# Ordering the reuse of the split-embedding buffer in a hand-synchronised DLRM tower kernel with half-batch loops and staged gathers

A Trainium2 kernel in raw Bass, reviewed for correctness before it was run.

## The reference

~~~python
import numpy as np
import jax
import jax.numpy as jnp
def _softmax(x, axis=-1):
    return jax.nn.softmax(x, axis=axis)
def _gelu(x):
    return jax.nn.gelu(x, approximate=True)
def _silu(x):
    return jax.nn.silu(x)
def _sigmoid(x):
    return jax.nn.sigmoid(x)
def _layernorm(x, axis=-1, eps=1e-05):
    m = jnp.mean(x, axis=axis, keepdims=True)
    v = jnp.var(x, axis=axis, keepdims=True)
    return (x - m) / jnp.sqrt(v + eps)
def _scatter_add(tgt, idx, src, axis=0):
    return tgt.at[idx].add(src)
def _segment_sum(src, seg, n):
    return jax.ops.segment_sum(src, seg, n)
kernel_name = 'mk_dlrm_tower_d1_rec_r8_782db6'
def setup_inputs(seed: int=0):
    np.random.seed(seed)
    _w = jnp.asarray
    def _rec_inputs():
        import jax
        import jax.numpy as jnp
        _tk = jax.random.key(seed)
        dense_ctx = jax.random.normal(jax.random.fold_in(_tk, 190), (2048, 16), jnp.float32)
        ids = jnp.stack([jax.random.randint(jax.random.fold_in(_tk, 200 + f), (2048,), 0, v, jnp.int32) for f, v in enumerate([125000, 1000, 1000, 1250, 12500, 1000, 1250, 12500, 1250, 1000, 12500, 1250, 125000, 125000, 12500, 12500, 1000, 12500, 1000, 1250, 1000, 12500, 12500, 1250, 1000, 1250, 1000, 1000, 1000, 1250, 1000, 1250])], axis=1)
        tbl_0 = 0.05 * jax.random.normal(jax.random.fold_in(_tk, 500 + 0), (125000, 64), jnp.float32)
        tbl_1 = 0.05 * jax.random.normal(jax.random.fold_in(_tk, 500 + 1), (1000, 64), jnp.float32)
        tbl_2 = 0.05 * jax.random.normal(jax.random.fold_in(_tk, 500 + 2), (1000, 64), jnp.float32)
        tbl_3 = 0.05 * jax.random.normal(jax.random.fold_in(_tk, 500 + 3), (1250, 64), jnp.float32)
        tbl_4 = 0.05 * jax.random.normal(jax.random.fold_in(_tk, 500 + 4), (12500, 64), jnp.float32)
        tbl_5 = 0.05 * jax.random.normal(jax.random.fold_in(_tk, 500 + 5), (1000, 64), jnp.float32)
        tbl_6 = 0.05 * jax.random.normal(jax.random.fold_in(_tk, 500 + 6), (1250, 64), jnp.float32)
        tbl_7 = 0.05 * jax.random.normal(jax.random.fold_in(_tk, 500 + 7), (12500, 64), jnp.float32)
        tbl_8 = 0.05 * jax.random.normal(jax.random.fold_in(_tk, 500 + 8), (1250, 64), jnp.float32)
        tbl_9 = 0.05 * jax.random.normal(jax.random.fold_in(_tk, 500 + 9), (1000, 64), jnp.float32)
        tbl_10 = 0.05 * jax.random.normal(jax.random.fold_in(_tk, 500 + 10), (12500, 64), jnp.float32)
        tbl_11 = 0.05 * jax.random.normal(jax.random.fold_in(_tk, 500 + 11), (1250, 64), jnp.float32)
        tbl_12 = 0.05 * jax.random.normal(jax.random.fold_in(_tk, 500 + 12), (125000, 64), jnp.float32)
        tbl_13 = 0.05 * jax.random.normal(jax.random.fold_in(_tk, 500 + 13), (125000, 64), jnp.float32)
        tbl_14 = 0.05 * jax.random.normal(jax.random.fold_in(_tk, 500 + 14), (12500, 64), jnp.float32)
        tbl_15 = 0.05 * jax.random.normal(jax.random.fold_in(_tk, 500 + 15), (12500, 64), jnp.float32)
        tbl_16 = 0.05 * jax.random.normal(jax.random.fold_in(_tk, 500 + 16), (1000, 64), jnp.float32)
        tbl_17 = 0.05 * jax.random.normal(jax.random.fold_in(_tk, 500 + 17), (12500, 64), jnp.float32)
        tbl_18 = 0.05 * jax.random.normal(jax.random.fold_in(_tk, 500 + 18), (1000, 64), jnp.float32)
        tbl_19 = 0.05 * jax.random.normal(jax.random.fold_in(_tk, 500 + 19), (1250, 64), jnp.float32)
        tbl_20 = 0.05 * jax.random.normal(jax.random.fold_in(_tk, 500 + 20), (1000, 64), jnp.float32)
        tbl_21 = 0.05 * jax.random.normal(jax.random.fold_in(_tk, 500 + 21), (12500, 64), jnp.float32)
        tbl_22 = 0.05 * jax.random.normal(jax.random.fold_in(_tk, 500 + 22), (12500, 64), jnp.float32)
        tbl_23 = 0.05 * jax.random.normal(jax.random.fold_in(_tk, 500 + 23), (1250, 64), jnp.float32)
        tbl_24 = 0.05 * jax.random.normal(jax.random.fold_in(_tk, 500 + 24), (1000, 64), jnp.float32)
        tbl_25 = 0.05 * jax.random.normal(jax.random.fold_in(_tk, 500 + 25), (1250, 64), jnp.float32)
        tbl_26 = 0.05 * jax.random.normal(jax.random.fold_in(_tk, 500 + 26), (1000, 64), jnp.float32)
        tbl_27 = 0.05 * jax.random.normal(jax.random.fold_in(_tk, 500 + 27), (1000, 64), jnp.float32)
        tbl_28 = 0.05 * jax.random.normal(jax.random.fold_in(_tk, 500 + 28), (1000, 64), jnp.float32)
        tbl_29 = 0.05 * jax.random.normal(jax.random.fold_in(_tk, 500 + 29), (1250, 64), jnp.float32)
        tbl_30 = 0.05 * jax.random.normal(jax.random.fold_in(_tk, 500 + 30), (1000, 64), jnp.float32)
        tbl_31 = 0.05 * jax.random.normal(jax.random.fold_in(_tk, 500 + 31), (1250, 64), jnp.float32)
        _rk = jax.random.fold_in(_tk, 7)
        W_top1 = 0.0428746 * jax.random.normal(jax.random.fold_in(_tk, 801), (544, 512), jnp.float32)
        W_top2 = 0.0441942 * jax.random.normal(jax.random.fold_in(_tk, 802), (512, 256), jnp.float32)
        W_top3 = 0.0625 * jax.random.normal(jax.random.fold_in(_tk, 803), (256, 1), jnp.float32)
        b_top1 = jnp.zeros((512,), jnp.float32)
        b_top2 = jnp.zeros((256,), jnp.float32)
        return (dense_ctx, ids, tbl_0, tbl_1, tbl_2, tbl_3, tbl_4, tbl_5, tbl_6, tbl_7, tbl_8, tbl_9, tbl_10, tbl_11, tbl_12, tbl_13, tbl_14, tbl_15, tbl_16, tbl_17, tbl_18, tbl_19, tbl_20, tbl_21, tbl_22, tbl_23, tbl_24, tbl_25, tbl_26, tbl_27, tbl_28, tbl_29, tbl_30, tbl_31, W_top1, b_top1, W_top2, b_top2, W_top3)
    dense_ctx, ids, tbl_0, tbl_1, tbl_2, tbl_3, tbl_4, tbl_5, tbl_6, tbl_7, tbl_8, tbl_9, tbl_10, tbl_11, tbl_12, tbl_13, tbl_14, tbl_15, tbl_16, tbl_17, tbl_18, tbl_19, tbl_20, tbl_21, tbl_22, tbl_23, tbl_24, tbl_25, tbl_26, tbl_27, tbl_28, tbl_29, tbl_30, tbl_31, W_top1, b_top1, W_top2, b_top2, W_top3 = _rec_inputs()
    def _L0_rec_setup():
        import jax, jax.numpy as jnp
        import numpy as np
        B, F, D = (512, 32, 64)
        II, JJ = np.triu_indices(F, k=1)
        P = II.shape[0]
        key = jax.random.key(seed)
        kx, kk = jax.random.split(key)
        x = jax.random.normal(kx, (B, F, D), dtype=jnp.float32)
        kernels = jax.random.normal(kk, (P, D, D), dtype=jnp.float32) * 0.001
        return {'x': x, 'kernels': kernels}
    _L0_rec_all = _L0_rec_setup()
    _L0_rec_in = {k: v for k, v in _L0_rec_all.items() if k in ('kernels',)}
    del _L0_rec_all
    return {'dense_ctx': dense_ctx, 'ids': ids, 'tbl_0': tbl_0, 'tbl_1': tbl_1, 'tbl_2': tbl_2, 'tbl_3': tbl_3, 'tbl_4': tbl_4, 'tbl_5': tbl_5, 'tbl_6': tbl_6, 'tbl_7': tbl_7, 'tbl_8': tbl_8, 'tbl_9': tbl_9, 'tbl_10': tbl_10, 'tbl_11': tbl_11, 'tbl_12': tbl_12, 'tbl_13': tbl_13, 'tbl_14': tbl_14, 'tbl_15': tbl_15, 'tbl_16': tbl_16, 'tbl_17': tbl_17, 'tbl_18': tbl_18, 'tbl_19': tbl_19, 'tbl_20': tbl_20, 'tbl_21': tbl_21, 'tbl_22': tbl_22, 'tbl_23': tbl_23, 'tbl_24': tbl_24, 'tbl_25': tbl_25, 'tbl_26': tbl_26, 'tbl_27': tbl_27, 'tbl_28': tbl_28, 'tbl_29': tbl_29, 'tbl_30': tbl_30, 'tbl_31': tbl_31, 'W_top1': W_top1, 'b_top1': b_top1, 'W_top2': W_top2, 'b_top2': b_top2, 'W_top3': W_top3, 'L0_rec_kernels': _L0_rec_in['kernels']}
def reference(dense_ctx, ids, tbl_0, tbl_1, tbl_2, tbl_3, tbl_4, tbl_5, tbl_6, tbl_7, tbl_8, tbl_9, tbl_10, tbl_11, tbl_12, tbl_13, tbl_14, tbl_15, tbl_16, tbl_17, tbl_18, tbl_19, tbl_20, tbl_21, tbl_22, tbl_23, tbl_24, tbl_25, tbl_26, tbl_27, tbl_28, tbl_29, tbl_30, tbl_31, W_top1, b_top1, W_top2, b_top2, W_top3, L0_rec_kernels):
    import jax
    import jax.numpy as jnp
    def _L0_rec_ref(x, kernels):
        import jax, jax.numpy as jnp
        import numpy as np
        B, F, D = (512, 32, 64)
        II, JJ = np.triu_indices(F, k=1)
        P = II.shape[0]
        z = jnp.sum(x, axis=-1)
        xi = x[:, II, :]
        xj = x[:, JJ, :]
        outer = jnp.einsum('bpd,pde,bpe->bp', xi, kernels, xj)
        return jnp.concatenate([z, outer], axis=1)
    e = jnp.stack([tbl_0[ids[:, 0]], tbl_1[ids[:, 1]], tbl_2[ids[:, 2]], tbl_3[ids[:, 3]], tbl_4[ids[:, 4]], tbl_5[ids[:, 5]], tbl_6[ids[:, 6]], tbl_7[ids[:, 7]], tbl_8[ids[:, 8]], tbl_9[ids[:, 9]], tbl_10[ids[:, 10]], tbl_11[ids[:, 11]], tbl_12[ids[:, 12]], tbl_13[ids[:, 13]], tbl_14[ids[:, 14]], tbl_15[ids[:, 15]], tbl_16[ids[:, 16]], tbl_17[ids[:, 17]], tbl_18[ids[:, 18]], tbl_19[ids[:, 19]], tbl_20[ids[:, 20]], tbl_21[ids[:, 21]], tbl_22[ids[:, 22]], tbl_23[ids[:, 23]], tbl_24[ids[:, 24]], tbl_25[ids[:, 25]], tbl_26[ids[:, 26]], tbl_27[ids[:, 27]], tbl_28[ids[:, 28]], tbl_29[ids[:, 29]], tbl_30[ids[:, 30]], tbl_31[ids[:, 31]]], axis=1)
    z = _L0_rec_ref(e, L0_rec_kernels)
    z = z.reshape(z.shape[0], -1)
    h = jnp.concatenate([z, dense_ctx], axis=1)
    h = jnp.maximum(h @ W_top1 + b_top1, 0.0)
    h = jnp.maximum(h @ W_top2 + b_top2, 0.0)
    y = h @ W_top3
    return y
_drawn_inputs = setup_inputs
def setup_inputs(seed=0):
    import zlib
    import numpy as np
    out = dict(_drawn_inputs(seed))
    spreads = {'b_top1': (0.0, 0.1), 'b_top2': (0.0, 0.1)}
    factors = {'L0_rec_kernels': 64.0}
    for name, (base, spread) in spreads.items():
        noise = np.random.default_rng([zlib.crc32(name.encode()), seed]).standard_normal(out[name].shape)
        drawn = base * np.exp(spread * noise) if base else spread * noise
        out[name] = jnp.asarray(drawn.astype(out[name].dtype))
    for name, factor in factors.items():
        out[name] = (out[name] * factor).astype(out[name].dtype)
    return out
~~~

## The kernel before

This version failed with a data race:

~~~text
RaceCondition: Single-core race (core 0)
WRITE(x_split) without proper synchronization with prior op WRITE(x_split) which is Activation instruction #7, but this WRITE is only synchronized with Activation instructions through #5.
Prior Instruction I-2210 : ACT Activation wait:S[unit_done]>=R[Activation_tmp_2199] out=[dt.float32r@x_split_set:[[2048, 128], [1, 1024]]] in=[dt.float32@x_dup_set:[[4096, 128], [1, 1024]], 0, 1, 0] func=ActivationFunctionType.Copy  update:S[x_high_ready]++1
Current Instruction I-2221 : ACT Activation wait:S[unit_done]>=R[Activation_tmp_2199] out=[dt.float32r@x_split_set:[[2048, 128], [1, 1024]]] in=[dt.float32@x_dup_set+2048:[[4096, 128], [1, 1024]], 0, 1, 0] func=ActivationFunctionType.Copy  update:S[x_high_ready]++1
~~~

~~~python
from contextlib import ExitStack
import concourse.bass as bass
from concourse import mybir
B, F, D = 2048, 32, 64
DENSE, H1, H2 = 16, 512, 256
HALVES = 2
HB = B // HALVES
NB = 512
CH = HB // NB
TILES = HB // 128
STAGES = F // 2
START = 1
P = 128
def pair_index(i, j):
    return i * F - i * (i + 1) // 2 + j - i - 1
def make_slots():
    slots = []
    for s in range(F):
        i = F - 1 - s
        slots.append((s, None))
        slots += [(s, m) for m in range(F // 2 - 1, (i + 1) // 2 - 1, -1)]
    return slots
SLOTS = make_slots()
NS = len(SLOTS)
UNITS = [(s, m) for s, m in SLOTS if m is not None]
NU = len(UNITS)
UNIT_OF = {}
SLOT_OF = []
for _k, (_s, _m) in enumerate(SLOTS):
    if _m is not None:
        UNIT_OF[_k] = len(SLOT_OF)
        SLOT_OF.append(_k)
FIRST = [SLOTS.index((s, None)) for s in range(F)]
UNITS_UPTO = [sum(1 for s, _ in UNITS if s <= t) for t in range(F)]
BLOCK = 32
BLOCKS = NS // BLOCK
ZROWS = 2 * NS
ZIN = ZROWS + DENSE
KC = (ZIN + P - 1) // P
KLAST = ZIN - (KC - 1) * P
KB = 4
KBATCH = NU // KB
KLEAD = 2
REDUCES = NS // 2
NEXT = HALVES - 1
assert HALVES == 2
AHEAD = 2
STAGE_AT = {FIRST[2 * a - 1 - (2 if a >= 8 else 0)]: a for a in range(AHEAD, STAGES)}
NEXT_AT = {226: 0, 242: 1}
SPLIT_AT = [0] + [FIRST[s] + min(2, sum(1 for t, _ in UNITS if t == s)) for s in range(F - 1)]
def z_row(k, t):
    b, kk = divmod(k, BLOCK)
    return b * 2 * BLOCK + (kk % 2) * BLOCK + 2 * (kk // 2) + t
def dlrm_tower(nc, ids, tables, kmat, dense_t, w1, b1, w2, b2, w3, out):
    fp32, fp32r, i32 = mybir.dt.float32, mybir.dt.float32r, mybir.dt.int32
    ALU = mybir.AluOpType
    ACT = mybir.ActivationFunctionType
    z_dram = nc.dram_tensor("z_scratch", (ZROWS, B), fp32).ap()
    ctx = ExitStack()
    with ctx:
        def sb(name, shape, dt=fp32):
            return ctx.enter_context(nc.sbuf_tensor(name, shape, dt))
        def pb(name, shape, dt=fp32):
            return ctx.enter_context(nc.psum_tensor(name, shape, dt))
        def sem(name):
            return ctx.enter_context(nc.semaphore(name))
        x_t = sb("x_t", [P, HALVES, STAGES, HB])
        idx = sb("idx", [P, F * TILES], i32)
        gathered = sb("gathered", [P, 2, TILES, 2, D])
        x_dup = sb("x_dup", [P, 4, HB])
        x_split = sb("x_split", [P, 2, HB], fp32r)
        k_raw = sb("k_raw", [P, 2, KB * P])
        k_high = sb("k_high", [P, 4, KB * P], fp32r)
        k_low = sb("k_low", [P, 4, KB * P], fp32r)
        prod = sb("prod", [P, 4, HB])
        z_out = sb("z_out", [P, 2, NB])
        ident = sb("ident", [P, P])
        sel = sb("sel", [P, 2 * BLOCK - 2])
        b1_sb = sb("b1_sb", [P, H1 // P])
        b2_sb = sb("b2_sb", [P, H2 // P])
        w3_sb = sb("w3_sb", [P, H2 // P])
        room = x_t[:, 0, :, :].rearrange("p a b -> p (a b)")
        at = [0]
        def take(n):
            at[0] += n
            assert at[0] <= STAGES * HB
            return room[:, at[0] - n:at[0]]
        w1_sb = take(KC * H1).rearrange("p (k n) -> p k n", k=KC)
        w2_sb = take(H1 // P * H2).rearrange("p (k n) -> p k n", k=H1 // P)
        z_sb = take(2 * KC * NB).rearrange("p (r k n) -> p r k n", r=2, k=KC)
        h1_sb = take(2 * (H1 // P) * NB).rearrange("p (r k n) -> p r k n", r=2, k=H1 // P)
        h2_sb = take(2 * (H2 // P) * NB).rearrange("p (r k n) -> p r k n", r=2, k=H2 // P)
        y_sb = gathered[0:1, :, :, :, :].rearrange("p a t f d -> p (a t f d)")[:, 0:B]
        m_ps = pb("m_ps", [P, 2, HB])
        acc = pb("acc", [P, 2, NB])
        tr = pb("tr", [P, CH, NB])
        consts_ready = sem("consts_ready")
        zeroed = sem("zeroed")
        sel_zeroed = sem("sel_zeroed")
        idx_loaded = sem("idx_loaded")
        stage_gathered = [sem(f"stage_gathered{r}") for r in range(2)]
        transposed = sem("transposed")
        xt_ready = sem("xt_ready")
        dup_loaded = [sem(f"dup_loaded{r}") for r in range(4)]
        x_high_ready = sem("x_high_ready")
        x_ready = sem("x_ready")
        k_loaded = [sem(f"k_loaded{r}") for r in range(2)]
        k_high_ready = sem("k_high_ready")
        k_ready = sem("k_ready")
        unit_done = sem("unit_done")
        prod_ready = sem("prod_ready")
        reduced = sem("reduced")
        z_ready = sem("z_ready")
        z_stored = [sem(f"z_stored{r}") for r in range(2)]
        small_loaded = sem("small_loaded")
        pool_turn = sem("pool_turn")
        dup_started = sem("dup_started")
        store_started = sem("store_started")
        weights_loaded = sem("weights_loaded")
        z_loaded = [sem(f"z_loaded{r}") for r in range(2)]
        h1_ready = sem("h1_ready")
        h2_ready = sem("h2_ready")
        y_summed = sem("y_summed")
        y_ready = sem("y_ready")
        y_stored = sem("y_stored")
        STAGE_INCS = (STAGES // 2) * 2 * TILES * 16
        MLP = B // NB
        STORES = [len(range(r, BLOCKS, 2)) for r in range(2)]
        h1_summed = sem("h1_summed")
        h2_summed = sem("h2_summed")
        def h1_ps(c, n):
            return m_ps[:, n // 2, (n % 2) * NB:(n % 2 + 1) * NB]
        def h2_ps(c, n):
            return acc[:, n, :]
        def y_ps(c):
            return tr[0:1, c % 2, :]
        block = ctx.enter_context(nc.Block())
        @block.gpsimd
        def _(pool):
            nc.gpsimd.memset(ident[:], 0.0).then_inc(zeroed, 1)
            pool.wait_ge(zeroed, 1)
            nc.gpsimd.affine_select(out=ident[:], in_=ident[:], compare_op=ALU.not_equal, fill=1.0,
                                    base=0, pattern=[[-1, P]], channel_multiplier=1).then_inc(consts_ready, 1)
            def load_ids(h, after):
                for r in range(2) if after else ():
                    pool.wait_ge(stage_gathered[r], h * STAGE_INCS)
                    pool.sem_inc(pool_turn, 1)
                pool.dma_start(idx[:], ids[h, :, :]).then_inc(idx_loaded, 16)
                pool.wait_ge(idx_loaded, 16 * h + 16)
                pool.sem_inc(pool_turn, 1)
            def gather(h, a, first=False):
                if not first:
                    pool.wait_ge(transposed, (h * STAGES + a - 1) * CH + START)
                    pool.sem_inc(pool_turn, 1)
                for t in range(TILES):
                    for f in range(2):
                        field = 2 * (STAGES - 1 - a) + f
                        col = (2 * a + f) * TILES + t
                        nc.gpsimd.indirect_dma_start(
                            out=gathered[:, a % 2, t, f, :], out_offset=None, in_=tables[field],
                            in_offset=bass.IndirectOffsetOnAxis(ap=idx[:, col:col + 1], axis=0),
                        ).then_inc(stage_gathered[a % 2], 16)
            load_ids(0, False)
            for a in range(AHEAD):
                gather(0, a, first=True)
            with pool.Fori(0, HALVES) as h:
                for a in range(AHEAD, STAGES):
                    gather(h, a)
                with pool.If(h < HALVES - 1):
                    load_ids(NEXT, True)
                    for a in range(AHEAD):
                        gather(NEXT, a)
        @block.sync
        def _(sp):
            sp.dma_start(b1_sb[:], b1).then_inc(small_loaded, 16)
            sp.dma_start(b2_sb[:], b2).then_inc(small_loaded, 16)
            sp.dma_start(w3_sb[:], w3).then_inc(small_loaded, 16)
            with sp.Fori(0, HALVES) as h:
                def load_k(kb):
                    sp.wait_ge(k_ready, h * KBATCH + (kb - 1 if kb >= 2 else 0) + START)
                    for half in range(2):
                        sp.dma_start(k_raw[half * D:half * D + D, kb % 2, :],
                                     kmat[:, kb * KB * P:(kb + 1) * KB * P]).then_inc(k_loaded[kb % 2], 16)
                def dup_x(s):
                    i = F - 1 - s
                    sp.wait_ge(x_ready, h * F + (s - 3 if s >= 4 else 0) + START)
                    sp.sem_inc(dup_started, 1)
                    sp.wait_ge(reduced, h * REDUCES + (FIRST[s - 4] // 2 + 1 if s >= 4 else 0) + START)
                    sp.sem_inc(dup_started, 1)
                    sp.wait_ge(xt_ready, h * (CH * STAGES) + CH * (s // 2 + 1) + START)
                    sp.sem_inc(dup_started, 1)
                    lo = (i % 2) * D
                    for half in range(2):
                        sp.dma_start(x_dup[half * D:half * D + D, s % 4, :],
                                     x_t[lo:lo + D, h, s // 2, :]).then_inc(dup_loaded[s % 4], 16)
                def store_z(b):
                    sp.wait_ge(z_ready, h * BLOCKS + b + 1 + START)
                    sp.sem_inc(store_started, 1)
                    for g in range(4):
                        row = b * 2 * BLOCK + (g // 2) * BLOCK
                        sp.dma_start(z_dram[row:row + BLOCK, bass.ds(h * HB + (g % 2) * NB, NB)],
                                     z_out[g * BLOCK:(g + 1) * BLOCK, b % 2, :]).then_inc(z_stored[b % 2], 16)
                for kb in range(KLEAD):
                    load_k(kb)
                for s in range(2 * AHEAD):
                    dup_x(s)
                for k in range(NS):
                    if k in STAGE_AT:
                        dup_x(2 * STAGE_AT[k])
                        dup_x(2 * STAGE_AT[k] + 1)
                    u = UNIT_OF.get(k)
                    if u is not None and u % KB == 0 and u // KB + KLEAD < KBATCH:
                        load_k(u // KB + KLEAD)
                    if k % BLOCK == 8 and k > BLOCK:
                        store_z(k // BLOCK - 1)
                store_z(BLOCKS - 1)
            sp.wait_ge(prod_ready, NU + START)
            sp.dma_start(w1_sb[:, 0:KC - 1, :], w1[0:(KC - 1) * P, :].rearrange("(k p) n -> p k n", p=P)).then_inc(weights_loaded, 16)
            sp.dma_start(w1_sb[0:KLAST, KC - 1, :], w1[(KC - 1) * P:ZIN, :]).then_inc(weights_loaded, 16)
            sp.dma_start(w2_sb, w2.rearrange("(k p) n -> p k n", p=P)).then_inc(weights_loaded, 16)
            for c in range(MLP):
                if c >= 2:
                    sp.wait_ge(h1_summed, (c - 1) * (H1 // P))
                cols = slice(c * NB, (c + 1) * NB)
                if c % CH == 0:
                    h = c // CH
                    for r in range(2):
                        sp.wait_ge(z_stored[r], START + (h + 1) * STORES[r] * 64)
                sp.dma_start(z_sb[:, c % 2, 0:KC - 1, :],
                             z_dram[0:(KC - 1) * P, cols].rearrange("(k p) n -> p k n", p=P)).then_inc(z_loaded[c % 2], 16)
                sp.dma_start(z_sb[0:KLAST - DENSE, c % 2, KC - 1, :], z_dram[(KC - 1) * P:ZROWS, cols]).then_inc(z_loaded[c % 2], 16)
                sp.dma_start(z_sb[KLAST - DENSE:KLAST, c % 2, KC - 1, :], dense_t[:, cols]).then_inc(z_loaded[c % 2], 16)
            sp.wait_ge(y_ready, MLP)
            sp.dma_start(out, y_sb).then_inc(y_stored, 16)
            sp.wait_ge(y_stored, 16)
        @block.scalar
        def _(act):
            for s_ in (xt_ready, x_high_ready, k_high_ready, z_ready, z_stored[0], z_stored[1]):
                act.sem_inc(s_, START)
            def keep_xt(h, a):
                for c in range(CH):
                    act.wait_ge(transposed, (h * STAGES + a) * CH + c + 1 + START)
                    nc.scalar.activation(x_t[:, h, a, c * NB:(c + 1) * NB], tr[:, c, :], ACT.Copy).then_inc(xt_ready, 1)
            for a in range(AHEAD):
                keep_xt(0, a)
            with act.Fori(0, HALVES) as h:
                def split_k(kb):
                    act.wait_ge(k_loaded[kb % 2], h * (32 * KBATCH // 2) + 32 * (kb // 2 + 1))
                    act.wait_ge(unit_done, h * NU + (KB * (kb - 3) if kb >= 4 else 0) + START)
                    nc.scalar.activation(k_high[:, kb % 4, :], k_raw[:, kb % 2, :], ACT.Copy).then_inc(k_high_ready, 1)
                def split_x(s):
                    act.wait_ge(dup_loaded[s % 4], h * (32 * F // 4) + 32 * (s // 4 + 1))
                    act.wait_ge(unit_done, h * NU + (UNITS_UPTO[s - 2] if s >= 2 else 0) + START)
                    nc.scalar.activation(x_split[:, s % 2, :], x_dup[:, s % 4, :], ACT.Copy).then_inc(x_high_ready, 1)
                def keep_z(b):
                    act.wait_ge(reduced, h * REDUCES + (b + 1) * BLOCK // 2 + START)
                    act.wait_ge(z_stored[b % 2], h * (64 * STORES[b % 2]) + 64 * (b // 2) + START)
                    nc.scalar.activation(z_out[:, b % 2, :], acc[:, b % 2, :], ACT.Copy).then_inc(z_ready, 1)
                for kb in range(KLEAD):
                    split_k(kb)
                for k in range(NS):
                    if k in STAGE_AT:
                        keep_xt(h, STAGE_AT[k])
                    if k in NEXT_AT:
                        with act.If(h < HALVES - 1):
                            keep_xt(NEXT, NEXT_AT[k])
                    u = UNIT_OF.get(k)
                    if u is not None and u % KB == 0 and u // KB + KLEAD < KBATCH:
                        split_k(u // KB + KLEAD)
                    for s in range(F):
                        if SPLIT_AT[s] == k:
                            split_x(s)
                    if k % BLOCK == 4 and k > BLOCK:
                        keep_z(k // BLOCK - 1)
                keep_z(BLOCKS - 1)
            act.wait_ge(small_loaded, 48)
            def keep_h1(c):
                if c >= 2:
                    act.wait_ge(h2_summed, (c - 1) * (H2 // P))
                for n in range(H1 // P):
                    act.wait_ge(h1_summed, c * (H1 // P) + n + 1)
                    last = nc.scalar.activation(h1_sb[:, c % 2, n, :], h1_ps(c, n), ACT.Relu,
                                                bias=b1_sb[:, n:n + 1])
                    last.then_inc(h1_ready, 1)
            def keep_h2(c):
                if c >= 2:
                    act.wait_ge(y_summed, c - 1)
                for n in range(H2 // P):
                    act.wait_ge(h2_summed, c * (H2 // P) + n + 1)
                    nc.scalar.activation(h2_sb[:, c % 2, n, :], h2_ps(c, n), ACT.Relu,
                                         bias=b2_sb[:, n:n + 1]).then_inc(h2_ready, 1)
            keep_h1(0)
            for c in range(MLP):
                if c + 1 < MLP:
                    keep_h1(c + 1)
                keep_h2(c)
        @block.vector
        def _(dve):
            for s_ in (x_ready, k_ready, prod_ready):
                dve.sem_inc(s_, START)
            nc.vector.memset(sel[:], 0.0).then_inc(sel_zeroed, 1)
            dve.wait_ge(sel_zeroed, 1)
            nc.vector.memset(sel[0:D, BLOCK - 2:BLOCK - 1], 1.0).then_inc(consts_ready, 1)
            nc.vector.memset(sel[D:P, BLOCK - 1:BLOCK], 1.0).then_inc(consts_ready, 1)
            with dve.Fori(0, HALVES) as h:
                def split_k(kb):
                    dve.wait_ge(k_high_ready, h * KBATCH + kb + 1 + START)
                    nc.vector.tensor_tensor(k_low[:, kb % 4, :], k_raw[:, kb % 2, :],
                                            k_high[:, kb % 4, :].bitcast(fp32), ALU.subtract).then_inc(k_ready, 1)
                def split_x(s):
                    dve.wait_ge(x_high_ready, h * F + s + 1 + START)
                    nc.vector.tensor_tensor(x_split[D:P, s % 2, :], x_dup[D:P, s % 4, :],
                                            x_split[D:P, s % 2, :].bitcast(fp32), ALU.subtract).then_inc(x_ready, 1)
                for kb in range(KLEAD):
                    split_k(kb)
                for k in range(NS):
                    u = UNIT_OF.get(k)
                    if u is not None:
                        m = SLOTS[k][1]
                        dve.wait_ge(unit_done, h * NU + u + 1 + START)
                        dve.wait_ge(reduced, h * REDUCES + (SLOT_OF[u - 4] // 2 + 1 if u >= 4 else 0) + START)
                        nc.vector.tensor_tensor(prod[:, u % 4, :], m_ps[:, u % 2, :],
                                                x_t[:, h, STAGES - 1 - m, :], ALU.mult).then_inc(prod_ready, 1)
                        if u % KB == 0 and u // KB + KLEAD < KBATCH:
                            split_k(u // KB + KLEAD)
                    for s in range(F):
                        if SPLIT_AT[s] == k:
                            split_x(s)
            for c in range(MLP):
                dve.wait_ge(y_summed, c + 1)
                nc.vector.tensor_copy(y_sb[0:1, c * NB:(c + 1) * NB], y_ps(c)).then_inc(y_ready, 1)
        @block.tensor
        def _(pe):
            for s_ in (transposed, unit_done, reduced):
                pe.sem_inc(s_, START)
            pe.wait_ge(consts_ready, 3)
            def transpose(h, a, first=False):
                pe.wait_ge(stage_gathered[a % 2], h * STAGE_INCS + (a // 2 + 1) * 2 * TILES * 16)
                for c in range(CH):
                    if not first:
                        pe.wait_ge(xt_ready, (h * STAGES + a - 1) * CH + c + 1 + START)
                    for t in range(NB // P):
                        last = nc.tensor.transpose(
                            tr[:, c, t * P:(t + 1) * P],
                            gathered[:, a % 2, c * (NB // P) + t, :, :].rearrange("p f d -> p (f d)"), ident[:])
                    last.then_inc(transposed, 1)
            for a in range(AHEAD):
                transpose(0, a, first=(a == 0))
            with pe.Fori(0, HALVES) as h:
                def multiply(k):
                    u, s = UNIT_OF[k], SLOTS[k][0]
                    if u % KB == 0:
                        pe.wait_ge(k_ready, h * KBATCH + u // KB + 1 + START)
                    if u == 0 or SLOTS[SLOT_OF[u - 1]][0] != s:
                        pe.wait_ge(x_ready, h * F + s + 1 + START)
                    pe.wait_ge(prod_ready, h * NU + (u - 1 if u >= 2 else 0) + START)
                    cols = slice((u % KB) * P, (u % KB + 1) * P)
                    for part, k_part in enumerate((k_high, k_low)):
                        for c in range(CH):
                            last = nc.tensor.matmul(m_ps[:, u % 2, c * NB:(c + 1) * NB], k_part[:, u // KB % 4, cols],
                                                    x_split[:, s % 2, c * NB:(c + 1) * NB],
                                                    start=(part == 0), stop=(part == 1))
                    last.then_inc(unit_done, 1)
                def reduce(t):
                    b, q = divmod(t, BLOCK // 2)
                    if q == 0:
                        pe.wait_ge(z_ready, h * BLOCKS + (b - 1 if b >= 2 else 0) + START)
                    for k in (2 * t, 2 * t + 1):
                        s, m = SLOTS[k]
                        if m is None:
                            pe.wait_ge(dup_loaded[s % 4], h * (32 * F // 4) + 32 * (s // 4 + 1))
                            data = x_dup[:, s % 4, :]
                        else:
                            pe.wait_ge(prod_ready, h * NU + UNIT_OF[k] + 1 + START)
                            data = prod[:, UNIT_OF[k] % 4, :]
                        for c in range(CH):
                            g = (k % 2) * 2 + c
                            last = nc.tensor.matmul(acc[g * BLOCK:(g + 1) * BLOCK, b % 2, :],
                                                    sel[:, BLOCK - 2 - 2 * q:2 * BLOCK - 2 - 2 * q],
                                                    data[:, c * NB:(c + 1) * NB],
                                                    start=(q == 0), stop=(q == BLOCK // 2 - 1))
                    last.then_inc(reduced, 1)
                for k in range(NS):
                    if k in STAGE_AT:
                        transpose(h, STAGE_AT[k])
                    if k in NEXT_AT:
                        with pe.If(h < HALVES - 1):
                            transpose(NEXT, NEXT_AT[k])
                    if k in UNIT_OF:
                        multiply(k)
                    if k % 2 == 1 and k > 1:
                        reduce(k // 2 - 1)
                reduce(REDUCES - 1)
            pe.wait_ge(weights_loaded, 48)
            pe.wait_ge(small_loaded, 48)
            pe.wait_ge(prod_ready, HALVES * NU + START)
            pe.wait_ge(z_ready, HALVES * BLOCKS + START)
            pe.wait_ge(xt_ready, HALVES * CH * STAGES + START)
            def layer1(c):
                pe.wait_ge(z_loaded[c % 2], 48 * (c // 2 + 1))
                for n in range(H1 // P):
                    if c:
                        pe.wait_ge(h1_ready, (c - 1) * (H1 // P) + n + 1)
                    for kc in range(KC):
                        rows = P if kc < KC - 1 else KLAST
                        last = nc.tensor.matmul(h1_ps(c, n), w1_sb[0:rows, kc, n * P:(n + 1) * P],
                                                z_sb[0:rows, c % 2, kc, :], start=(kc == 0), stop=(kc == KC - 1))
                    last.then_inc(h1_summed, 1)
            def layer2(c):
                pe.wait_ge(h1_ready, (c + 1) * (H1 // P))
                for n in range(H2 // P):
                    if c:
                        pe.wait_ge(h2_ready, (c - 1) * (H2 // P) + n + 1)
                    for kc in range(H1 // P):
                        last = nc.tensor.matmul(h2_ps(c, n), w2_sb[:, kc, n * P:(n + 1) * P],
                                                h1_sb[:, c % 2, kc, :], start=(kc == 0), stop=(kc == H1 // P - 1))
                    last.then_inc(h2_summed, 1)
            def layer3(c):
                pe.wait_ge(h2_ready, (c + 1) * (H2 // P))
                if c >= 2:
                    pe.wait_ge(y_ready, c - 1)
                for kc in range(H2 // P):
                    last = nc.tensor.matmul(y_ps(c), w3_sb[:, kc:kc + 1], h2_sb[:, c % 2, kc, :],
                                            start=(kc == 0), stop=(kc == H2 // P - 1))
                last.then_inc(y_summed, 1)
            layer1(0)
            for c in range(MLP):
                if c + 1 < MLP:
                    layer1(c + 1)
                layer2(c)
                layer3(c)
def kernel(**inputs):
    import numpy as np
    import concourse.bacc as bacc
    from concourse.bass_utils import run_bass_kernel_spmd
    ids = np.asarray(inputs["ids"])
    k_in = np.asarray(inputs["L0_rec_kernels"])
    w1_in = np.asarray(inputs["W_top1"])
    ids_l = ids.reshape(HALVES, TILES, P, STAGES, 2)[:, :, :, ::-1, :].transpose(0, 2, 3, 4, 1)
    k_l = np.zeros((D, NU, 2, D), k_in.dtype)
    w1_l = np.zeros((ZIN, H1), w1_in.dtype)
    for k, (s, m) in enumerate(SLOTS):
        i = F - 1 - s
        if m is None:
            w1_l[z_row(k, 0)] = w1_in[i]
            continue
        for t in range(2):
            if 2 * m + t > i:
                p = pair_index(i, 2 * m + t)
                k_l[:, UNIT_OF[k], t, :] = k_in[p]
                w1_l[z_row(k, t)] = w1_in[F + p]
    w1_l[ZROWS:] = w1_in[w1_in.shape[0] - DENSE:]
    arrays = {
        "ids": np.ascontiguousarray(ids_l).reshape(HALVES, P, F * TILES),
        "kmat": k_l.reshape(D, NU * P),
        "dense_t": np.ascontiguousarray(np.asarray(inputs["dense_ctx"]).T),
        "w1": w1_l,
        "b1": np.ascontiguousarray(np.asarray(inputs["b_top1"]).reshape(H1 // P, P).T),
        "w2": np.ascontiguousarray(inputs["W_top2"]),
        "b2": np.ascontiguousarray(np.asarray(inputs["b_top2"]).reshape(H2 // P, P).T),
        "w3": np.ascontiguousarray(np.asarray(inputs["W_top3"]).reshape(H2 // P, P).T),
    }
    for f in range(F):
        arrays[f"tbl_{f}"] = np.ascontiguousarray(inputs[f"tbl_{f}"])
    nc = bacc.Bacc("TRN2", target_bir_lowering=False, num_devices=1)
    aps = {name: nc.dram_tensor(f"in_{name}", a.shape, mybir.dt.from_np(a.dtype), kind="ExternalInput").ap()
           for name, a in arrays.items()}
    out = nc.dram_tensor("out_y", (1, B), mybir.dt.float32, kind="ExternalOutput").ap()
    dlrm_tower(nc, aps["ids"], [aps[f"tbl_{f}"] for f in range(F)], aps["kmat"], aps["dense_t"],
               aps["w1"], aps["b1"], aps["w2"], aps["b2"], aps["w3"], out)
    r = run_bass_kernel_spmd(nc, [{f"in_{n}": a for n, a in arrays.items()}], core_ids=[0])
    return np.asarray(r.results[0]["out_y"]).reshape(B, 1)
~~~

## The change

The kernel gathers 32 embedding fields in 16 two-field stages, transposes them on the PE, forms the pairwise bilinear terms in split float32r precision, and feeds the sums to a three-layer MLP, all with explicit semaphores. The change makes the Scalar engine wait on `x_ready` before it refills a slot of the two-deep `x_split` ring. A slot is then rewritten only after the Vector engine has finished the split that used it two fields earlier, including field 0, which has no multiply units of its own.

~~~diff
--- before.py
+++ after.py
@@ -250,8 +250,9 @@
                     nc.scalar.activation(k_high[:, kb % 4, :], k_raw[:, kb % 2, :], ACT.Copy).then_inc(k_high_ready, 1)
                 def split_x(s):
                     act.wait_ge(dup_loaded[s % 4], h * (32 * F // 4) + 32 * (s // 4 + 1))
                     act.wait_ge(unit_done, h * NU + (UNITS_UPTO[s - 2] if s >= 2 else 0) + START)
+                    act.wait_ge(x_ready, h * F + (s - 1 if s >= 2 else 0) + START)
                     nc.scalar.activation(x_split[:, s % 2, :], x_dup[:, s % 4, :], ACT.Copy).then_inc(x_high_ready, 1)
                 def keep_z(b):
                     act.wait_ge(reduced, h * REDUCES + (b + 1) * BLOCK // 2 + START)
                     act.wait_ge(z_stored[b % 2], h * (64 * STORES[b % 2]) + 64 * (b // 2) + START)
~~~

## The check

The check is the build for the chip, then a run in the instruction-level simulator with its race detector on. The run must end, and the outputs must be finite and agree with the reference within bounds. The ways it can end:

A. it passes
B. a data race: two accesses to the same memory (SBUF, PSUM or DRAM) that nothing orders, a PSUM bank conflict among them
C. a semaphore race: a wait that different increments can meet, or an increment or clear that is not ordered with a wait and can change what the wait sees
D. deadlock or hang: instructions wait on each other for ever, whether the build finds the cycle, the simulator stops, or the run times out
E. NaN or inf turns up in an output or on the way
F. wrong values: finite, but they differ from the reference by more than the check allows
G. a read of memory that was never written or still holds another tile's data, or an access out of bounds
H. the build refuses the kernel: no space, an operand or instruction that the hardware rules do not allow, or a check of the builder such as low-precision accumulation
I. the chip stops the program with an error

## The review, before the run

Constants: units(s) = ceil(s/2), so NU = 256, NS = 288, BLOCKS = 9, KBATCH = 64, REDUCES = 144. FIRST begins 0, 1, 3, 5, 8, 11.

**The reported race.** `UNITS_UPTO[0]` is 0, so split_x(2) used to wait only for `unit_done >= START`. Nothing tied it to split_x(0). The new wait is `x_ready >= h*F + s-1 + START`. After DVE split_x(s-2), `x_ready` is exactly h*F + (s-2) + 1 + START. That split waited on `x_high_ready`, so the earlier ACT write is covered too. For s >= 3, `unit_done` still covers the PE reads. The race is closed, and DVE runs split_x(0) at k=0, so the wait adds no cycle.

**Other rings, checked and safe.**
- `x_dup`: dup_x(s) waits for DVE split s-4 and for the reduce that read that slot.
- `k_raw`: load_k(kb) waits `kb - 1`, so DVE split_k(kb-2) is done.
- `k_high`/`k_low`: `KB*(kb-3)` units covers the last unit of batch kb-4.
- `m_ps`: `u - 1` products means product u-2 is read. Each slot is two whole banks.
- `prod`: waits for the reduce of unit u-4.
- `acc` and `z_out`: two slots each, ordered by `z_ready` and `z_stored`.
- `tr`: one bank per chunk, ordered by `transposed` and `xt_ready`.
- `gathered`: gather(a) waits for all transposes of stage a-2.
- PSUM: 4 + 2 + 2 = 8 banks, exactly full.
- `sel` windows, `z_row` and the store rows agree. Padded `w1_l` rows are zero against finite data.

**The stage schedule.** This is the place that deserves the least trust:

`STAGE_AT = {FIRST[2 * a - 1 - (2 if a >= 8 else 0)]: a for a in range(AHEAD, STAGES)}`

- a=7 gives FIRST[13].
- a=8 gives FIRST[16 - 1 - 2] = FIRST[13].
- Both keys are slot 55, so the later value wins and `STAGE_AT[55]` is 8.
- The dict has 13 entries for 14 stages. Stage 7 is never passed to `transpose`, `keep_xt` or `dup_x`, although Pool still gathers it because its loop runs `range(AHEAD, STAGES)`.

Counts at k=55, h=0, after stages 0 to 6:
- `transposed` = 7*2 + 1 = 15, and `xt_ready` = 15.
- Pool: gather(8) waits `transposed >= 7*2 + 1 = 15`, which passes. gather(9) waits for 17, which is not reached.
- PE: transpose(0, 8) waits `stage_gathered[0] >= 5*256`, which is met. It then waits `xt_ready >= (8-1)*2 + 0 + 1 + 1 = 16`. The value is 15, and keep_xt(0, 7), which was to raise it to 16, is never called.
- ACT: keep_xt(0, 8) waits `transposed >= 8*2 + 0 + 1 + 1 = 18`. The value is 15, and PE is stuck.
- SP: dup_x(16) waits `xt_ready >= 2*9 + 1 = 19`, also out of reach.
- DVE waits on `unit_done` for units after slot 55, which PE never issues.

No engine can move. The Trainium skill's "Debugging Trainium Hangs" names an unsatisfiable set of semaphore waits as a first cause of a hang, and this is one.

**Why the earlier run did not show it.** The race was raised at slot 2 of the first half, far before slot 55. With that race gone, the run can travel on.

**Does anything fail earlier?** Slots 2 to 54 were traced. STAGE_AT entries at 5, 11, 19, 29 and 41 handle stages 2 to 6 in order. keep_z(0) at k=36 follows reduce(15) at k=33, and store_z(0) follows at k=40. For these stages dup_x(2a+1) waits on a reduce PE issues before that stage's slot, for example slot 7 against slot 11 for a=3. No unordered pair was found. Same-engine rewrites on ACT, DVE and PE each close through another engine's semaphore. The build accepted the same code with one wait fewer, and PE already issues three register waits in a row.

**Numerics.** The high/low split of both operands would hold precision, but no output is reached.

Chances: A 2, B 4, C 1, D 90, E 0.5, F 1, G 0.5, H 0.5, I 0.5.

Forecast: D.

## The result

The version deadlocked.

~~~text
DeadlockException: Deadlock detected!
simulate(): machine quiescent with 13 timeline(s) still parked — deadlock:
  core 0 I-1418: parked on SemWait { wait: SyncWait { sync_type: semaphore, id: 107, ant_name: Some("xt_ready"), wait_mode: sem_ge_reg, wait_value: None, wait_reg: Some("SP_tmp_1415") }, receive_overhead_ns: 0 }
  core 0 I-3691: parked on SemWait { wait: SyncWait { sync_type: semaphore, id: 118, ant_name: Some("unit_done"), wait_mode: sem_ge_reg, wait_value: None, wait_reg: Some("DVE_tmp_3688") }, receive_overhead_ns: 11 }
  core 0 I-562: parked on SemWait { wait: SyncWait { sync_type: semaphore, id: 106, ant_name: Some("transposed"), wait_mode: sem_ge_reg, wait_value: None, wait_reg: Some("Pool_tmp_559") }, receive_overhead_ns: 8 }
  core 0 I-6017: parked on DeviceAcquire { device: Engine { engine: PE, component: WAIT_STAGE }, role: OTHER, parts: DeviceParts { mask: 65535, mode: 0 } }
  core 0 I-6017: parked on SemWait { wait: SyncWait { sync_type: semaphore, id: 107, ant_name: Some("xt_ready"), wait_mode: sem_ge_reg, wait_value: None, wait_reg: Some("PE_tmp_6014") }, receive_overhead_ns: 29 }
  core 0 I-6018: parked on DeviceAcquire { device: Engine { engine: PE, component: WAIT_STAGE }, role: OTHER, parts: DeviceParts { mask: 65535, mode: 0 } }
  core 0 I-6019: parked on DeviceAcquire { device: Engine { engine: PE, component: WAIT_STAGE }, role: OTHER, parts: DeviceParts { mask: 65535, mode: 0 } }
  core 0 I-6020: parked on DeviceAcquire { device: Engine { engine: PE, component: WAIT_STAGE }, role: OTHER, parts: DeviceParts { mask: 65535, mode: 0 } }
  core 0 I-6022: parked on DeviceAcquire { device: Engine { engine: PE, component: WAIT_STAGE }, role: OTHER, parts: DeviceParts { mask: 65535, mode: 0 } }
  core 0 I-8918: parked on SemWait { wait: SyncWait { sync_type: semaphore, id: 106, ant_name: Some("transposed"), wait_mode: sem_ge_reg, wait_value: None, wait_reg: Some("Activation_tmp_2512") }, receive_overhead_ns: 4 }
  Core 0: PE waits for ACT, ACT waits for PE.
  The program has branches, so an instruction said to be still to come may never run.
  Core 0: PE is stuck at I-6017 (Matmult, kernel.py:344): xt_ready (Sem107) is 15 and must be >= 16. ACT I-2256 (Activation, kernel.py:243) adds 1 on each pass of its loop, and ACT is stuck in that loop at I-8918; 29 more instructions would add to it.
[cut]
~~~

## The repair

A later version passed the same check. Against the failing version:

~~~diff
--- before.py
+++ after.py
@@ -45,7 +45,8 @@
 NEXT = HALVES - 1
 assert HALVES == 2
 AHEAD = 2
-STAGE_AT = {FIRST[2 * a - 1 - (2 if a >= 8 else 0)]: a for a in range(AHEAD, STAGES)}
+STAGE_AT = {FIRST[2 * a - 1 - (a >= 8) - (a >= 11)]: a for a in range(AHEAD, STAGES)}
+assert len(STAGE_AT) == STAGES - AHEAD
 NEXT_AT = {226: 0, 242: 1}
 SPLIT_AT = [0] + [FIRST[s] + min(2, sum(1 for t, _ in UNITS if t == s)) for s in range(F - 1)]
 def z_row(k, t):
~~~

## Why

**The fault.** One line fixes at which slots stages 2 to 15 are handled:

`STAGE_AT = {FIRST[2 * a - 1 - (2 if a >= 8 else 0)]: a for a in range(AHEAD, STAGES)}`

For a=7 the index is 13. For a=8 it is 16 - 1 - 2 = 13 as well. `FIRST[13]` is slot 55, so the two stages share one dict key and the later one wins. The dict keeps 13 entries for 14 stages, and stage 7 is gone.

SP, ACT and PE all ask `if k in STAGE_AT`, so none of them ever handles stage 7. Their semaphore targets still count it, because they are computed from `a`. Pool loops over `range(AHEAD, STAGES)` and does gather it.

**The order of events in the first half (h=0).** Stages 0 to 6 run normally. With `START`, both `transposed` and `xt_ready` then stand at 1 + 7*2 = 15.

At slot 55 PE calls `transpose(h, 8)`. Inside it, the wait on `xt_ready` comes before the transposes that raise `transposed`. The target is (8-1)*2 + 0 + 1 + 1 = 16. This is the printed line: "xt_ready (Sem107) is 15 and must be >= 16".

At its own slot 55 ACT calls `keep_xt(h, 8)`. There the wait on `transposed` comes before the activation that raises `xt_ready`. Its target is 8*2 + 0 + 1 + 1 = 18, and the value is 15.

So PE waits for an ACT increment that lies behind ACT's wait, and ACT waits for PE increments that lie behind PE's wait. Stage 7 would have brought both counters to 17, which satisfies PE's 16 and lets it raise `transposed` to 18.

The other printed waiters follow:
- SP, in `dup_x(16)`, needs `xt_ready` >= 2*9 + 1 = 19.
- Pool, in `gather(h, 9)`, needs `transposed` >= 8*2 + 1 = 17.
- DVE needs `unit_done` for the unit at slot 56, which PE has not issued.

The tool's count agrees. It names one ACT instruction in the loop that adds to `xt_ready` and "29 more". The loop body holds 13*2 for the stages in `STAGE_AT` and 2*2 for `NEXT_AT`, which is 30. Fourteen stages would give 32.

**Why it appeared only now.** The `STAGE_AT` line was already in the earlier version. That run stopped at a race between the `x_split` fills for fields 0 and 2, at slots 0 and 2. The added `act.wait_ge(x_ready, ...)` removed that race and the run reached slot 55. The new wait plays no part in the deadlock; no printed line is parked on `x_ready`.

**The repair.** The new index is `2 * a - 1 - (a >= 8) - (a >= 11)`. For a = 2 to 15 it gives 3, 5, 7, 9, 11, 13, 14, 16, 18, 19, 21, 23, 25, 27, all different. Stage 7 now has slot 55 to itself, and stage 8 moves to `FIRST[14]`, slot 63. Stages 9 and 10 move one field later, and stages 11 to 15 stay where they were.

This cures the fault: the missing transpose, copy and duplication are now issued, and the version passed. The `assert len(STAGE_AT) == STAGES - AHEAD` cures nothing by itself; it turns any later collision into an error when the module loads.

**Not settled.** Ten of the 13 parked timelines are printed. No run with another placement of stages 8 to 10 is shown.

## On a chip

The fault would do harm on a chip: PE and ACT would each wait on a semaphore value that only instructions behind the other's wait could produce, so the kernel would hang until the runtime's timeout. This rests on the code's counts and on the Trainium skill's "Debugging Trainium Hangs", which lists an unsatisfiable set of waits among the causes of a hang; no chip run is shown.

## The review in hindsight

The review was right in letter and in cause. The deciding step was to evaluate the `STAGE_AT` comprehension at its boundary: "a=8 gives FIRST[16 - 1 - 2] = FIRST[13]", the same key as a=7. It then counted what was left, "The dict has 13 entries for 14 stages".

It carried that into numbers for each engine. Its target of 16 against a value of 15 on `xt_ready` is what the tool printed. Its waiters for SP (`xt_ready`), Pool and ACT (`transposed`) and DVE (`unit_done`) match the parked lines.

It also did not stop at the changed line. It judged the `x_ready` wait sound, saw that the earlier run had ended at slot 2, and went on to code that the earlier run had not reached. The rings it called safe are borne out, as far as the check shows, by the repaired version, which passed with only `STAGE_AT` altered and an assert added. No real flaw stands out.

## What to carry to other kernels

When a schedule is a dict whose keys come from a formula, work out the keys on both sides of every conditional step in it and compare the number of entries with the number of items, because a repeated key silently drops one. An assert on the length costs one line. When semaphore targets are computed from an item's number, one skipped item can leave later targets out of reach. When a fix removes an early failure, trace the code beyond the old stopping point, since the failed run did not test it.
